# A change to a kernel

A Trainium2 kernel in raw Bass. Each change is traced through the code before it is run; then its result is given, and at the end why.

## The inputs

From the reference program:

~~~python
kernel_name = 'mk_hybrid_d1_jaxref_r8_27f811'
~~~

The reference program's inputs, by name, type and shape:

~~~text
L0_attn_a_x: float32 [8, 256, 128]
L0_attn_a_w_in_g: float32 [384, 128]
L0_attn_a_b_in_g: float32 [384]
L0_attn_a_w_out_g: float32 [128, 128]
L0_attn_a_b_out_g: float32 [128]
L0_attn_a_w_in_l: float32 [384, 128]
L0_attn_a_b_in_l: float32 [384]
L0_attn_a_w_out_l: float32 [128, 128]
L0_attn_a_b_out_l: float32 [128]
L0_attn_a_w_f: float32 [128, 256]
L0_attn_a_b_f: float32 [128]
L0_attn_b_w_qkv: float32 [128, 512]
L0_attn_b_b_qkv: float32 [512]
L0_attn_b_w_g: float32 [128, 256]
L0_attn_b_b_g: float32 [256]
L0_attn_b_w_p: float32 [256, 128]
L0_attn_b_b_p: float32 [128]
L0_ffn_cn_w1: float32 [128, 128]
L0_ffn_cn_b1: float32 [128]
L0_ffn_cn_w2: float32 [128, 64]
L0_ffn_cn_b2: float32 [64]
L0_ffn_cn_w3: float32 [64, 32]
L0_ffn_cn_b3: float32 [32]
L0_ffn_cn_w4: float32 [32, 1]
L0_ffn_cn_b4: float32 [1]
L0_ffn_gc_w1: float32 [128, 64]
L0_ffn_gc_b1: float32 [64]
L0_ffn_gc_w2: float32 [64, 32]
L0_ffn_gc_b2: float32 [32]
L0_ffn_gc_w3: float32 [32, 1]
L0_ffn_gc_b3: float32 [1]
L0_ffn_adaptive_range: float32 [1]
~~~

## The kernel

This version passes the check below. Parts that the changes do not touch are left out, as marked.

~~~python
from contextlib import ExitStack
import concourse.bass as bass
from concourse import mybir
F32 = mybir.dt.float32
F32R = mybir.dt.float32r
ALU = mybir.AluOpType
ACT = mybir.ActivationFunctionType
AX_X = mybir.AxisListType.X
P = 128
BATCH, SEQ, E = 8, 256, 128
TOK = BATCH * SEQ
TILES = TOK // P
UT = 512
UNITS = TOK // UT
TPU = UT // P
EPS = 1e-5
AH, AD = 16, 8
AG, AJ = 4, 4
# ... lines 19 to 22 left out
def columns(spec):
    at, out = 0, {}
    for name, width in spec:
# ... lines 26 to 28 left out
W_ATT, W_ATT_N = columns([
    ("in_l", 3 * E), ("in_g", 3 * E), ("b_in_l", 2), ("b_in_g", 2),
    ("out_g", E), ("out_l", E), ("f_g", E), ("f_l", E), ("b_v_g", P), ("b_v_l", P), ("b_out_g", P), ("b_out_l", P), ("b_f", E)])
W_REST, W_REST_N = columns([
# ... lines 33 to 37 left out
CONST, CONST_N = columns([
    ("ident", P), ("cos_q", SEQ), ("sin_q", SEQ), ("cos_k", SEQ), ("sin_k", SEQ),
    ("heads", 2 * E), ("causal", P), ("mean", 32), ("spread", 4 * P), ("centre", P), ("sign", 1)])
class Chain:
    def __init__(self, eng, sem):
        self.eng, self.sem, self.n = eng, sem, 0
    def after(self, ins):
        self.n += 1
        ins.then_inc(self.sem, 1)
        self.eng.wait_ge(self.sem, self.n)
def layernorm_buffers(nc, ctx):
    sb = lambda name, shape: ctx.enter_context(nc.sbuf_tensor(f"ln_{name}", shape, F32))
    return {"xn": sb("xn", [P, TILES, E]), "xt": sb("xt", [P, TOK]), "stats": sb("stats", [P, TILES, 6]),
            "mv": sb("mv", [P, TILES, 2]), "std": sb("std", [P, TILES]), "rstd": sb("rstd", [P, TILES]),
            "shift": sb("shift", [P, TILES]),
            "eps": sb("eps", [P, 1])}
class LayerNorm:
    def __init__(self, nc, ctx, mem, tag):
        def sem(name):
            return ctx.enter_context(nc.semaphore(f"{tag}_{name}"))
        self.nc, self.x_res, self.bank = nc, mem["x_res"], None
        self.ident = mem["const"][:, CONST["ident"][0]:CONST["ident"][0] + P]
        ln = mem["ln"]
        self.xn, self.xt, self.stats, self.mv = ln["xn"], ln["xt"], ln["stats"], ln["mv"]
        self.std, self.rstd, self.shift, self.eps = ln["std"], ln["rstd"], ln["shift"], ln["eps"]
# ... lines 63 to 84 left out
    def normalise(self, act, u):
        act.wait_ge(self.rstd_ready, u + 1)
        for i in range(TPU * u, TPU * (u + 1)):
            self.nc.scalar.activation(self.xn[:, i, :], self.x_res[:, i, :], ACT.Identity,
                                      scale=self.rstd[:, i:i + 1], bias=self.shift[:, i:i + 1]
                                      ).then_inc(self.xn_ready, 1)
    def normalise_on_vector(self, dve, chain, u):
# ... lines 92 to 95 left out
        for i in range(TPU * u, TPU * (u + 1)):
            nc.vector.tensor_scalar(self.xn[:, i, :], self.x_res[:, i, :], self.mv[:, i, 0:1],
                                    self.rstd[:, i:i + 1], ALU.subtract, ALU.mult).then_inc(self.xn_ready, 1)
    def deviation(self, act, u):
        tiles = slice(TPU * u, TPU * (u + 1))
        act.wait_ge(self.var_ready, u + 1)
        self.nc.scalar.activation(self.std[:, tiles], self.mv[:, tiles, 1], ACT.Sqrt, bias=self.eps[:, 0:1]
                                  ).then_inc(self.std_ready, 1)
# ... lines 104 to 108 left out
    def copy(self, act, u):
        act.wait_ge(self.turned, u + 1)
        self.nc.scalar.copy(self.xt[:, UT * u:UT * (u + 1)], self.bank(u)[:, :]).then_inc(self.xt_ready, 1)
KINDS = "lg"
A_UNITS = 2 * UNITS
BATCHES = TOK // SEQ
HALVES = 2 * BATCHES
HT = UT // 2
EARLY = ("proj",)
def unit_of(v):
# ... lines 119 to 173 stand in the diff
    events, quads = attention_events()
    first_quad = [sum(quads[:v]) for v in range(HALVES + 1)]
    pair_keys, keys = [], []
    for e in events:
        if e[0] == "weights":
            keys += [("w", "g"), ("w", "l")]
            pair_keys.append(("bias",))
        elif e[0] in ("max", "fuse"):
# ... lines 182 to 184 left out
        elif e[0] in ("xt", "proj", "shift", "next_xt"):
# ... lines 186 to 188 left out
    filled = {key: n + 1 for n, key in enumerate(key for key in keys if key[0] not in ("xt", "next_xt"))}
    pair_filled = {key: n + 1 for n, key in enumerate(pair_keys)}
    exp_count = {("st", *e[1:]): n + 1 for n, e in enumerate(e for e in events if e[0] == "exp")}
    max_count = {e: n + 1 for n, e in enumerate(e for e in events if e[0] == "max")}
    with ExitStack() as ctx:
        def sb(name, shape, dt=F32):
            return ctx.enter_context(nc.sbuf_tensor(name, shape, dt))
        def ps(name, shape):
            return ctx.enter_context(nc.psum_tensor(name, shape, F32))
# ... lines 198 to 211 stand in the diff
        den = sb("a_den", [P, AH * UT // P])
        rec = sb("a_rec", [P, AH * UT // P])
        o_rec = sb("a_o_rec", [P, UT])
# ... lines 215 to 220 stand in the diff
        ln.bank = lambda u: work[use[("xt", u)] % 3]
# ... lines 222 to 229 stand in the diff
        bias_ready = sem("bias_ready")
        bias_added = sem("bias_added")
        work_mm = sem("work_mm")
# ... lines 233 to 240 stand in the diff
        mrow_placed = sem("mrow_placed")
        probs_ready = sem("probs_ready")
        pv_done = sem("pv_done")
        o_evacuated = sem("o_evacuated")
        o_stored, r_stored = sem("o_stored"), sem("r_stored")
        val_loaded, den_loaded, rec_loaded = sem("val_loaded"), sem("den_loaded"), sem("rec_loaded")
        rec_ready = sem("rec_ready")
        o_scaled = sem("o_scaled")
# ... lines 249 to 252 left out
        def in_bank(eng, key):
            eng.wait_ge(work_mm, filled[key])
# ... lines 255 to 258 left out
        def read(key):
            kind = key[0]
            if kind == "proj":
                _, u, part = key
# ... lines 263 to 267 left out
            return {"xt": ln.xt_ready, "next_xt": ln_next.xt_ready, "shift": mrow_ready}[kind], key[1] + 1
        def emptied(key):
            if key[0] == "max":
                return max_done, max_count[key]
            return (bias_ready, 1) if key[0] == "bias" else (x_done, key[1] + 1)
        @block.sync
        def _(sp):
# ... lines 275 to 330 stand in the diff
                    if b >= 1:
                        sp.wait_ge(val_loaded, 32 * b)
                        sp.wait_ge(den_loaded, 32 * b)
                    sp.dma_start(dram["o"].rearrange("a p t -> p a t"), o_raw[:, :, :]).then_inc(o_stored, 16)
                elif e[0] == "o_load":
# ... lines 336 to 346 stand in the diff
                    b = e[1]
                    sp.wait_ge(rec_ready, b + 1)
                    if b >= 1:
                        sp.wait_ge(rec_loaded, 16 * b)
                    sp.dma_start(dram["r"], rec[:, :]).then_inc(r_stored, 16)
# ... lines 352 to 357 stand in the diff
        def _(pool):
            nc.gpsimd.memset(ln.eps[:, :], EPS).then_inc(eps_set, 1)
            for i in range(4):
                nc.gpsimd.memset(vx[i][:, :, :, :], 0.0).then_inc(pool_chain, 1)
                pool.wait_ge(pool_chain, 1 + i)
                for g in range(AG):
                    last = nc.gpsimd.memset(vx[i][:, :, 4 * g:4 * g + 4, 24 + g], 1.0)
                last.then_inc(zeroed, 1)
            for e in events:
                if e[0] == "biases":
                    pool.wait_ge(bias_ready, 1)
                    pool.wait_ge(ln.xn_ready, TILES)
# ... lines 370 to 372 left out
                elif e[0] == "scale":
# ... lines 374 to 376 left out
                    if b >= 2:
                        pool.wait_ge(pair_mm, pair_filled[("fuse", b - 2)])
                    nc.gpsimd.tensor_tensor(o_nrm[b % 2][:, :], o_val[:, :], o_rec[:, :], ALU.mult
                                            ).then_inc(o_scaled, 1)
        @block.vector
        def _(dve):
            chain = Chain(dve, dve_chain)
# ... lines 384 to 390 stand in the diff
                    ln.normalise_on_vector(dve, chain, e[1])
                elif e[0] == "next_stats":
                    dve.wait_ge(x_done, 2 * e[1] + 2)
                    ln_next.statistics(chain, e[1])
                elif e[0] == "next_norm":
                    ln_next.normalise_on_vector(dve, chain, e[1])
                elif e[0] == "proj" and e[2] != "v":
# ... lines 398 to 409 stand in the diff
                    nc.vector.tensor_tensor(bias[:, :], bank[:, 0:E], wa[:, col("b_f")], ALU.add).then_inc(bias_ready, 1)
                elif e[0] == "max":
                    _, v, c, pair = e
                    bank = in_pair(dve, e)
                    most = mx[:, :, :].rearrange("p (t j) g -> p j g t", j=AJ)[:, 2 * pair:2 * pair + 2]
                    if kind_of(v) == "g":
                        nc.vector.tensor_reduce(most[:, :, c, :], bank[:, :].rearrange("p (j t k) -> p j t k", j=2, t=2),
                                                AX_X, ALU.max).then_inc(max_done, 1)
                    else:
                        nc.vector.tensor_reduce(most[:, :, 2 * c:2 * c + 2, :],
                                                bank[:, :].rearrange("p (j g t k) -> p j g t k", j=2, g=2, t=2),
                                                AX_X, ALU.max).then_inc(max_done, 1)
                elif e[0] == "minus":
                    v = e[1]
# ... lines 424 to 431 stand in the diff
                elif e[0] == "r_store":
                    b = e[1]
                    dve.wait_ge(den_loaded, 32 * (b + 1))
                    if b >= 1:
                        dve.wait_ge(r_stored, 16 * b)
                    nc.vector.reciprocal(rec[:, :], den[:, :]).then_inc(rec_ready, 1)
                elif e[0] == "fuse":
                    b = e[1]
                    bank = in_pair(dve, e)
                    dve.wait_ge(bias_added, 1)
                    xs = x_res[:, 2 * b:2 * b + 2, :].rearrange("p i e -> p (i e)")
                    nc.vector.tensor_tensor(xs, bank[:, 0:SEQ], xs, ALU.add).then_inc(x_done, 1)
# ... lines 444 to 454 stand in the diff
                    ln_next.copy(act, e[1])
                elif e[0] == "proj" and e[2] != "v":
# ... lines 457 to 468 stand in the diff
                    bank = in_bank(act, e)
                    act.wait_ge(zeroed, 1 + u % 4)
                    if u >= 4:
                        act.wait_ge(pv_done, first_quad[4 * (u // 2 - 2) + 2 + u % 2 + 1])
                    for g in range(AG):
                        off = 8 * (g % 3)
                        ins = nc.scalar.copy(
                            vx[u % 4][:, :, 4 * g:4 * g + 4, off:off + 8],
                            bank[:, :].rearrange("p (t g j d) -> p t g j d", t=TPU, g=AG, j=AJ)[:, :, g, :, :])
                    ins.then_inc(v_ready, 1)
                elif e[0] == "weights":
                    for n, k in enumerate("gl"):
                        bank = in_bank(act, ("w", k))
                        nc.scalar.copy(w_out[k][:, :], bank[:, 0:E]).then_inc(w_ready, 1)
                elif e[0] == "shift":
# ... lines 484 to 490 stand in the diff
                    n = first_quad[v] + c
                    bank = in_bank(act, ("st", v, c, j))
                    if n >= 3:
                        act.wait_ge(pv_done, n - 2)
                    nc.scalar.activation(probs[n % 3][:, 512 * j:512 * (j + 1)], bank[:, :],
                                         ACT.Exp, scale=A_SCALE).then_inc(probs_ready, 1)
                elif e[0] == "evac":
                    v = e[1]
# ... lines 499 to 504 stand in the diff
        @block.tensor
        def _(pe):
            def fill(key):
                n = use[key]
                if n >= 3:
                    pe.wait_ge(*read(keys[n - 3]))
                return work[n % 3]
            def fill_pair(key):
                n = pair_use[key]
                if n >= 2:
# ... lines 515 to 553 stand in the diff
                u, b = unit_of(v), v // 2 % 2
                n = first_quad[v] + c
                pe.wait_ge(probs_ready, 4 * n + 4)
# ... lines 557 to 582 left out
            pe.wait_ge(ident_loaded, 16)
            taken = False
            for e, following in zip(events, events[1:] + [("end",)]):
                if taken:
                    taken = False
                elif e[0] == "xt":
                    fill(e)
                    ln.turn(pe, e[1])
                elif e[0] == "next_xt":
                    fill(e)
                    ln_next.turn(pe, e[1])
# ... lines 594 to 600 stand in the diff
                    if part == "v":
                        for t in range(TPU):
# ... lines 603 to 609 stand in the diff
                    for k in "gl":
                        bank = fill(("w", k))
                        pe.matmul(bank[:, 0:E], wa[:, col("out_" + k)], wa[:, col("f_" + k)], start=True, stop=True
                                  ).then_inc(work_mm, 1)
                    bank = fill_pair(("bias",))
                    pe.wait_ge(w_ready, 2)
                    for n, k in enumerate("gl"):
                        pe.matmul(bank[:, 0:E], wa[:, col("b_out_" + k)], wa[:, col("f_" + k)],
                                  start=(n == 0), stop=False)
                        ins = pe.matmul(bank[:, 0:E], wa[:, col("b_v_" + k)], w_out[k][:, :],
# ... lines 620 to 623 left out
                    scores_and_maxima(None, [e, following] if taken else [e])
                elif e[0] == "shift":
                    v = e[1]
# ... lines 627 to 633 stand in the diff
                    taken = following[0] == "max"
                    scores_and_maxima(e, [following] if taken else [])
                elif e[0] == "pv":
                    outputs(*e[1:])
                elif e[0] == "fuse":
                    b = e[1]
                    bank = fill_pair(e)
                    pe.wait_ge(o_scaled, b + 1)
# ... lines 642 to 648 left out
def coupled_events():
    def slot(i, n, k, m):
        c, d = 2 * k, 2 * k + 1
        ev = [("tanh", c, m), ("tanh", d, m), ("l2", i, n), ("zc", k, m), ("c", c, m), ("c", d, m), ("zcopy", k, m)]
# ... lines 653 to 656 left out
    ev = [("a", 0), ("a", 1), ("g1", 0, 0), ("g1", 1, 0), ("ctx",), ("l2", 0, 0), ("a", 2), ("glob", 0), ("g2", 0, 0),
# ... lines 658 to 667 left out
def coupled_stage(nc, mem, tag, out, ln, ln_next):
    events = coupled_events()
    done, seen = {}, {}
    for e in events:
        seen[e[0]] = seen.get(e[0], 0) + 1
        done[e] = seen[e[0]]
    with ExitStack() as ctx:
        def sb(name, shape):
            return ctx.enter_context(nc.sbuf_tensor(f"{tag}_{name}", shape, F32))
        def ps(name, shape):
            return ctx.enter_context(nc.psum_tensor(f"{tag}_{name}", shape, F32))
        def sem(name):
            return ctx.enter_context(nc.semaphore(f"{tag}_{name}"))
        x_res, w, const = mem["x_res"], mem["w_rest"], mem["const"]
# ... lines 682 to 742 left out
        def _(dve):
            chain = Chain(dve, dve_chain)
# ... lines 745 to 750 left out
            for e in events:
# ... lines 752 to 764 left out
                if e[0] == "c":
                    _, t, n = e
                    dve.wait_ge(t_ready, done[("tanh", t, n)])
                    for b in range(2):
                        cols = slice(SEQ * b, SEQ * (b + 1))
# ... lines 770 to 827 left out
        def _(act):
# ... lines 829 to 831 left out
            for e in events:
# ... lines 833 to 848 left out
                elif e[0] == "glob":
# ... lines 850 to 854 left out
                    else:
                        nc.scalar.activation(tg[:, :], pg[:, 2 * BATCH:3 * BATCH], ACT.Tanh, bias=hg3[:, 0:1],
                                             scale=0.5).then_inc(glob_act, 1)
# ... lines 858 to 869 left out
                elif e[0] == "alpha":
                    u = e[1]
                    act.wait_ge(ab_ready, u // 2 + 1)
                    for k in range(TPU):
                        n, t = TPU * u + k, TPU * (u % 2) + k
                        ins = nc.scalar.activation(axn[:, n, :], ln.xn[:, n, :], ACT.Copy,
                                                   scale=ab[u // 2][:, 4, t:t + 1])
# ... lines 877 to 952 left out
def retention_events():
    ev = []
    for u in range(UNITS + 1):
        after = {}
        if u > 0:
            after = {1: [("var", u - 1)], 2: [("rec", u - 1)],
# ... lines 959 to 974 left out
def retention_stage(nc, mem, ln, ln_next):
    with ExitStack() as ctx:
        def sb(name, shape):
            return ctx.enter_context(nc.sbuf_tensor(f"r_{name}", shape, F32))
        def ps(name, shape):
            return ctx.enter_context(nc.psum_tensor(f"r_{name}", shape, F32))
        def sem(name):
            return ctx.enter_context(nc.semaphore(f"r_{name}"))
        x_res, w, const = mem["x_res"], mem["w_rest"], mem["const"]
# ... lines 984 to 1008 left out
        filled = {key: n + 1 for n, key in enumerate(mine)}
        ln_next.bank = lambda u: work[use[("next_xt", u)] % 3]
        centred = sem("centred")
        zeroed = sem("zeroed")
        work_mm = sem("work_mm")
# ... lines 1014 to 1026 left out
        rec_ready = sem("rec_ready")
# ... lines 1028 to 1036 left out
        def read(key):
            kind = key[0]
# ... lines 1039 to 1083 left out
        def _(dve):
            chain = Chain(dve, dve_chain)
# ... lines 1086 to 1176 left out
        def _(pe):
            def fill(key):
                if use[key] >= 3:
                    pe.wait_ge(*read(keys[use[key] - 3]))
                return work[use[key] % 3]
            for key, src in ((("w_v",), "vt"), (("b_v",), "b_v")):
# ... lines 1183 to 1186 left out
                ins.then_inc(work_mm, 1)
            for u in range(UNITS):
                cols = slice(UT * u, UT * (u + 1))
                for k in ("q", "qs", "k", "ks"):
                    pe.matmul(fill((k, u))[:, :], wcol(k), ln.xt[:, cols], start=True, stop=True).then_inc(work_mm, 1)
                pe.wait_ge(centred, 1)
                for half in range(2):
# ... lines 1194 to 1198 left out
                    ins.then_inc(work_mm, 1)
                for hg in range(HG):
                    pe.matmul(fill((f"g{hg}", u))[:, :], wcol("gate")[:, P * hg:P * (hg + 1)], ln.xt[:, cols],
                              start=True, stop=True).then_inc(work_mm, 1)
            for e in events:
                if e[0] == "kt":
# ... lines 1205 to 1210 left out
                    ins.then_inc(work_mm, 1)
# ... lines 1212 to 1222 left out
                elif e[0] == "u":
# ... lines 1224 to 1230 left out
                    ins.then_inc(work_mm, 1)
# ... lines 1232 to 1249 left out
                elif e[0] == "var":
# ... lines 1251 to 1258 left out
                    ins.then_inc(work_mm, 1)
                elif e[0] == "spread":
                    _, u, hg = e
                    bank = fill(e)
                    pe.wait_ge(rec_ready, u + 1)
# ... lines 1264 to 1267 left out
                    ins.then_inc(work_mm, 1)
                elif e[0] == "proj":
                    u = e[1]
                    bank = fill(e)
# ... lines 1272 to 1274 left out
                            ins = pe.matmul(bank[:, P * t:P * (t + 1)], gated[hg][:, P * t:P * (t + 1)],
                                            wcol(f"p{hg}"), start=(hg == 0), stop=(hg == HG - 1))
                    ins.then_inc(work_mm, 1)
                elif e[0] == "next_xt":
# ... lines 1279 to 1287 stand in the diff
        mem = {
            "x_res": ctx.enter_context(nc.sbuf_tensor("x_res", [P, TILES, E], F32)),
            "w_att": ctx.enter_context(nc.sbuf_tensor("w_att", [P, W_ATT_N], F32)),
            "w_rest": ctx.enter_context(nc.sbuf_tensor("w_rest", [P, W_REST_N], F32)),
            "const": ctx.enter_context(nc.sbuf_tensor("const", [P, CONST_N], F32)),
            "rest_loaded": ctx.enter_context(nc.semaphore("rest_loaded")),
        }
        mem["ln"] = layernorm_buffers(nc, ctx)
        ln = [LayerNorm(nc, ctx, mem, f"ln{i}") for i in range(4)]
# ... lines 1297 to 1300 left out
def _constants():
    import numpy as np
    aux = np.zeros((2, 2, 8, UT), np.float32)
# ... lines 1304 to 1313 left out
    scale = scale_vec[None, :].astype(np.float64) ** (pos[:, None].astype(np.float64) / 512.0)
# ... lines 1315 to 1325 left out
    const = np.zeros((P, CONST_N), np.float32)
    def put(name, a):
        at, n = CONST[name]
# ... lines 1329 to 1347 left out
        at, n = spec[name]
# ... lines 1349 to 1351 left out
def kernel(**inputs):
# ... lines 1353 to 1361 left out
    rows = np.concatenate([order[:3].transpose(1, 0, 2).reshape(-1), order[3].reshape(-1)])
# ... lines 1363 to 1380 left out
    rest = _pack(W_REST, W_REST_N, {
# ... lines 1382 to 1390 left out
    aux, const = _constants()
    nc = _bacc.Bacc("TRN2", target_bir_lowering=False, num_devices=1)
    arrays = {"x": a["a_x"].reshape(TOK, E), "w_att": att, "w_rest": rest, "aux": aux, "const": const}
    ins = {n: nc.dram_tensor("in_" + n, v.shape, F32, kind="ExternalInput").ap() for n, v in arrays.items()}
# ... lines 1395 to 1398 left out
~~~

## The check

Each version is built for the chip and then run in the instruction-level simulator with its race detector on. The run must end, and the outputs must be finite and agree with the reference within bounds. A version can fail by a data race, a semaphore race, a deadlock, NaN or inf, wrong values, a read of memory that it has not written, or a refusal by the build. The simulator fills memory that was never written with NaN and refuses most reads of bytes that still belong to an earlier tile.

## Change 1, to the kernel above

~~~diff
--- before.py
+++ after.py
@@ -119,55 +119,79 @@
     return 2 * (v // 4) + v % 2
 def kind_of(v):
     return KINDS[v % 2]
+RING = 3
+LEAD = 7
+def slot_of(v):
+    return RING * (v % 2) + v // 2 % RING
+def placed(v):
+    n = v // (2 * RING)
+    return 16 * (6 * (n + 1) + n)
 def attention_events():
     quads = [4 if kind_of(v) == "g" else 2 for v in range(HALVES)]
+    steps = [(v, c) for v in range(HALVES) for c in range(quads[v])]
     more = {}
-    add = lambda v, c, *ev: more.setdefault((v, c), []).extend(ev)
+    add = lambda n, *ev: more.setdefault(n, []).extend(ev)
+    first = [sum(quads[:v]) for v in range(HALVES + 1)]
     for p in range(1, UNITS):
-        add(p - 1, 0, ("normalise", p), ("xt", p))
-        add(4 * (p - 1), 1, ("proj", 2 * p, "k"), ("proj", 2 * p, "q"))
-        add(4 * (p - 1) + 1, 0, ("proj", 2 * p, "v"), ("load", 4 * p), ("proj", 2 * p + 1, "k"))
-        add(4 * (p - 1) + 1, 1, ("proj", 2 * p + 1, "q"), ("proj", 2 * p + 1, "v"), ("load", 4 * p + 1))
-        add(4 * (p - 1) + 3, 0, ("load", 4 * p + 2))
-        add(4 * p, 0, ("load", 4 * p + 3))
-    add(1, 2, ("weights",))
-    add(3, 1, ("biases",))
+        at = first[4 * (p - 1)]
+        add(at, ("proj", 2 * p, "k"))
+        add(at + 1, ("proj", 2 * p, "q"))
+        add(at + 2, ("proj", 2 * p, "v"), ("parts", 4 * p))
+        add(at + 3, ("proj", 2 * p + 1, "k"))
+        add(at + 4, ("proj", 2 * p + 1, "q"), ("parts", 4 * p + 1))
+        add(at + 5, ("proj", 2 * p + 1, "v"))
+        add(at + 6, ("parts", 4 * p + 2))
+        add(at + 8, ("parts", 4 * p + 3))
+    for p in range(2, UNITS):
+        add(2 * p - 2, ("normalise", p))
+        add(2 * p - 1, ("xt", p))
+    add(4, ("weights",))
+    add(5, ("biases",))
     for v in range(HALVES):
-        add(v, quads[v] - 1, ("evac", v))
+        add(first[v + 1] - 1, ("evac", v))
     for b in range(BATCHES):
-        add(2 * b + 2, 0, ("o_store", b))
-        add(2 * b + 2, 1, ("o_load", b))
-        add(2 * b + 3, 1, ("r_store", b))
-        add(2 * b + 3, 2, ("r_load", b))
-        add(2 * b + 3, 3, ("scale", b))
-        add(2 * b + 4, 1, ("fuse", b))
-    maxima = lambda v: [("max", v, c, pair) for c in range(quads[v]) for pair in range(2)]
-    ev = [("xt", 0)] + [("proj", 0, part) for part in "kqv"] + [("load", 0)]
-    ev += [("proj", 1, part) for part in "kqv"] + [("load", 1), ("load", 2), ("load", 3)]
-    ev += maxima(0) + [("minus", 0), ("shift", 0)] + maxima(1) + [("minus", 1), ("shift", 1)]
-    steps = [(v, c) for v in range(HALVES) for c in range(quads[v])]
-    ev += [("st", 0, 0, 0), ("st", 0, 0, 1)]
+        done = first[2 * b + 2] - 1
+        add(done, ("o_store", b))
+        add(done + 1, ("o_load", b))
+        add(done + 2, ("r_store", b))
+        add(done + 3, ("r_load", b), ("scale", b))
+        add(done + 5, ("fuse", b))
+    pairs_of = lambda quad: [("max", *quad, 1), ("max", *quad, 0)]
+    ev = [("xt", 0), ("proj", 0, "k"), ("proj", 0, "q"), ("parts", 0), ("aux",), ("dev", 1), ("proj", 1, "k"), ("proj", 1, "q"),
+          ("parts", 1), ("parts", 2), ("parts", 3), ("rest",), ("dev", 2), ("dev", 3), ("proj", 0, "v"), ("normalise", 1), ("xt", 1),
+          ("proj", 1, "v")]
+    for n, quad in enumerate(steps[:6]):
+        if n == 5:
+            ev += [e for couple in zip([("st", 0, 0, 0), ("st", 0, 0, 1)], pairs_of(quad)) for e in couple]
+        else:
+            ev += pairs_of(quad)
+        if quad[1] == quads[quad[0]] - 1:
+            ev += [("minus", quad[0]), ("shift", quad[0])]
     for n, (v, c) in enumerate(steps):
-        ahead = [("max", v + 2, c, 1 - pair) for pair in range(2)] if v + 2 < HALVES else [None, None]
-        after = [("st", *steps[n + 1], pair) for pair in range(2)] if n + 1 < len(steps) else [None, None]
+        ahead = steps[6:LEAD + 1] if n == 0 else steps[n + LEAD:n + LEAD + 1]
+        couples = [("st", *steps[n + 1], pair) for pair in range(2)] if n + 1 < len(steps) else [None, None]
         ev += [("exp", v, c, j) for j in range(4)]
         if n > 0:
-            ev += more.pop(steps[n - 1], [])
-        for part, couple in enumerate(zip(after, ahead)):
-            ev += [e for e in couple if e]
+            ev += more.pop(n - 1, [])
+        for part in range(2):
+            ev += [couples[part]] if couples[part] else []
+            ev += [pairs_of(ahead[0])[part]] if ahead else []
             if part == 0 and n > 0 and steps[n - 1][1] < quads[steps[n - 1][0]] - 1:
                 ev.append(("pv", *steps[n - 1], 1))
+        for quad in ahead[1:]:
+            ev += pairs_of(quad)
         ev.append(("pv", v, c, 0))
         if c == quads[v] - 1:
             ev.append(("pv", v, c, 1))
-        if c == quads[v] - 1 and v + 2 < HALVES:
-            ev.append(("minus", v + 2))
-            more.setdefault((v, c), []).insert(0, ("shift", v + 2))
+        for quad in ahead:
+            if quad[1] == quads[quad[0]] - 1:
+                ev.append(("minus", quad[0]))
+                more.setdefault(n, []).insert(0, ("shift", quad[0]))
     tail = [ev_ for key in sorted(more) for ev_ in more[key]]
     last = UNITS - 1
     early = [("next_stats", p) for p in range(last)] + [("next_norm", p) for p in range(last)]
     early += [("next_xt", p) for p in range(last)]
-    at = tail.index(("evac", HALVES - 1)) + 1
+    at = tail.index(("o_store", BATCHES - 1)) + 1
     ev += tail[:at] + early + tail[at:] + [("next_stats", last), ("next_norm", last), ("next_xt", last)]
     return ev, quads
 def attention_stage(nc, mem, dram, x_in, ln, ln_next):
@@ -198,14 +222,14 @@
         def sem(name):
             return ctx.enter_context(nc.semaphore(name))
         x_res, wa, const = mem["x_res"], mem["w_att"], mem["const"]
-        qst = [sb(f"a_qst{i}", [P, AG, UT], F32R) for i in range(2)]
-        kst = [sb(f"a_kst{i}", [P, AG, UT], F32R) for i in range(2)]
+        qst = sb("a_qst", [P, 2 * RING, AG, HT], F32R)
+        kst = sb("a_kst", [P, 2 * RING, AG, HT], F32R)
         vx = [sb(f"a_vx{i}", [P, TPU, AH, 32]) for i in range(4)]
         probs = [sb(f"a_probs{i}", [P, 2048]) for i in range(3)]
-        hi = {k: sb(f"a_{k}hi", [P, UT], F32R) for k in "kq"}
-        lo = {k: sb(f"a_{k}lo", [P, UT], F32R) for k in "kq"}
+        hi = {(k, kind): sb(f"a_{k}hi_{kind}", [P, UT], F32R) for k in "kq" for kind in KINDS}
+        lo = {(k, kind): sb(f"a_{k}lo_{kind}", [P, UT], F32R) for k in "kq" for kind in KINDS}
         mx = sb("a_mx", [P, 2 * AJ, AG])
-        ml = sb("a_ml", [P, 2 * AJ, 2, AG], F32R)
+        ml = sb("a_ml", [P, 2, 2, AJ * AG], F32R)
         mrow = sb("a_mrow", [32, HT], F32R)
         o_raw = sb("a_o_raw", [P, 2, UT])
         o_val = sb("a_o_val", [P, UT])
@@ -215,6 +239,7 @@
         o_nrm = [sb(f"a_o_nrm{i}", [P, UT]) for i in range(2)]
         w_out = {k: sb(f"a_w_out_{k}", [P, E]) for k in KINDS}
         bias = sb("a_bias", [P, E])
+        b_in = sb("a_b_in", [P, 4])
         pairs = [ps(f"a_pair{i}", [P, 1024]) for i in range(2)]
         work = [ps(f"a_work{i}", [P, 512]) for i in range(3)]
         pv_bank = ps("a_pv", [P, 512])
@@ -222,8 +247,9 @@
         ln_next.bank = lambda u: work[use[("next_xt", u)] % 3]
         xt = ln.xt
         x_loaded = [sem(f"x_loaded{p}") for p in range(UNITS)]
-        ident_loaded, w_loaded, w_out_loaded, aux_set = (
-            sem(n) for n in ("ident_loaded", "w_loaded", "w_out_loaded", "aux_set"))
+        ident_loaded, w_loaded, w_out_loaded = (sem(n) for n in ("ident_loaded", "w_loaded", "w_out_loaded"))
+        marks_set = sem("marks_set")
+        marks_loaded = [sem(f"marks_loaded_{kind}") for kind in KINDS]
         eps_set = sem("eps_set")
         zeroed = sem("zeroed")
         w_ready = sem("w_ready")
@@ -233,8 +259,7 @@
         pair_mm = sem("pair_mm")
         max_done = sem("max_done")
         hi_ready, lo_ready = sem("hi_ready"), sem("lo_ready")
-        parts_stored = sem("parts_stored")
-        qk_loaded = [sem(f"qk_loaded{i}") for i in range(4)]
+        parts_placed = [sem(f"parts_placed{i}") for i in range(2 * RING)]
         v_ready = sem("v_ready")
         ml_ready = sem("ml_ready")
         mrow_ready = sem("mrow_ready")
@@ -275,56 +300,61 @@
             x_tiles = x_in.rearrange("(i p) e -> p i e", p=P)
             load_x = lambda p: sp.dma_start(x_res[:, TPU * p:TPU * (p + 1), :], x_tiles[:, TPU * p:TPU * (p + 1), :]
                                             ).then_inc(x_loaded[p], 16)
+            stack_row = 2 * RING * AG * HT
+            def at_row(stack, row, slot):
+                first = stack[row:row + 1, slot, 0, 0:1].bitcast(F32)
+                return first.tensor, first.offset
+            def load_marks(kind):
+                for which, stack in enumerate((kst, qst)):
+                    marks = dram["marks"][kind, which]
+                    sp.dma_start(bass.AP(*at_row(stack, 3, RING * kind), [[4 * stack_row, AJ * AD], [HT, RING * AG], [1, HT]]).bitcast(F32),
+                                 bass.AP(marks.tensor, marks.offset, [[UT, AJ * AD], [0, RING * AG], [1, HT]])
+                                 ).then_inc(marks_loaded[kind], 16)
             load_x(0)
+            aux, marks = dram["aux"], dram["marks"]
+            for src, dst, n in ((0, 0, 1), (1, 4, 1), (2, 1, 3), (5, 5, 3)):
+                sp.dma_start(bass.AP(marks.tensor, marks.offset + UT * dst, [[AJ * AD * UT, 4], [AD * UT, AJ], [1, n * UT]]),
+                             bass.AP(aux.tensor, aux.offset + UT * src, [[AD * UT, 4], [0, AJ], [1, n * UT]])).then_inc(marks_set, 16)
             sp.dma_start(const[:, 0:P], dram["const"][:, 0:P]).then_inc(ident_loaded, 16)
             first = W_ATT["out_g"][0]
             sp.dma_start(wa[:, 0:first], dram["w_att"][:, 0:first]).then_inc(w_loaded, 16)
-            for p in range(1, UNITS):
+            at, n = W_ATT["b_in_l"][0], W_ATT_N
+            for j in range(AJ):
+                sp.dma_start(b_in[32 * j:32 * j + 32, :], bass.AP(dram["w_att"].tensor, dram["w_att"].offset + 8 * j * n + at, [[n, AD], [32 * n, AG], [1, 4]])
+                             ).then_inc(w_loaded, 16)
+            load_x(1)
+            sp.wait_ge(marks_set, 64)
+            load_marks(0)
+            for p in range(2, UNITS):
                 load_x(p)
-            for kind in range(2):
-                for which in range(2):
-                    dst = dram["parts"][kind][which].rearrange("(h r) t -> h r t", r=32)[:, 24:32, :]
-                    src = dram["aux"][kind, which]
-                    sp.dma_start(dst, bass.AP(src.tensor, src.offset, [[0, AH], [UT, 8], [1, UT]])
-                                 ).then_inc(aux_set, 16)
             for e in events:
-                if e[0] == "proj" and e[2] != "v":
-                    _, u, k = e
-                    n = "kq".index(k)
-                    if u >= 2 and n == 0:
-                        for b in range(2):
-                            sp.wait_ge(qk_loaded[2 * b + u % 2], 32 * (u // 2))
-                    sp.wait_ge(hi_ready, 2 * u + n + 1)
-                    sp.wait_ge(lo_ready, 2 * u + n + 1)
-                    scratch = dram["parts"][u % 2][n].rearrange("(h r) t -> h r t", r=32)
-                    for part, r in zip((("hi", "lo", "hi"), ("hi", "hi", "lo"))[n], range(3)):
-                        src = (hi if part == "hi" else lo)[k]
-                        sp.dma_start(scratch[:, 8 * r:8 * r + 8, :], src[:, :].bitcast(F32)
-                                     ).then_inc(parts_stored, 16)
-                elif e[0] == "load":
+                if e[0] == "aux":
+                    load_marks(1)
+                elif e[0] == "parts":
                     v = e[1]
-                    u, b = unit_of(v), v // 2 % 2
-                    cols = slice(HT * b, HT * (b + 1))
-                    sp.wait_ge(parts_stored, 96 * (u + 1))
-                    if v < 4:
-                        sp.wait_ge(aux_set, 64)
-                    else:
-                        sp.wait_ge(work_mm, filled[("st", v - 4, quads[v - 4] - 1, 3)])
-                    for which, stack in enumerate((kst, qst)):
-                        sp.dma_start(stack[u % 2][:, :, cols].bitcast(F32),
-                                     dram["parts"][u % 2][which].rearrange("(g p) t -> p g t", p=P)[:, :, cols]
-                                     ).then_inc(qk_loaded[v % 4], 16)
-                    if v == 2:
-                        sp.dma_start(wa[:, first:], dram["w_att"][:, first:]).then_inc(w_out_loaded, 16)
-                        sp.dma_start(const[:, P:], dram["const"][:, P:]).then_inc(mem["rest_loaded"], 16)
-                        sp.dma_start(mem["w_rest"][:, :], dram["w_rest"]).then_inc(mem["rest_loaded"], 16)
+                    u, b, slot = unit_of(v), v // 2 % 2, slot_of(v)
+                    if v >= 2 * RING:
+                        sp.wait_ge(work_mm, filled[("st", v - 2 * RING, quads[v] - 1, 3)])
+                        zeros = dram["marks"][0, 1, 0]
+                        sp.dma_start(bass.AP(*at_row(qst, 3, slot), [[16 * stack_row, 2 * AJ], [HT, AG], [1, HT]]).bitcast(F32),
+                                     bass.AP(zeros.tensor, zeros.offset, [[0, 2 * AJ], [0, AG], [1, HT]])
+                                     ).then_inc(parts_placed[slot], 16)
+                    for n, (k, stack) in enumerate((("k", kst), ("q", qst))):
+                        sp.wait_ge(lo_ready, 2 * u + n + 1)
+                        for part, r in zip((("hi", "lo", "hi"), ("hi", "hi", "lo"))[n], range(3)):
+                            src = (hi if part == "hi" else lo)[k, kind_of(v)]
+                            sp.dma_start(bass.AP(*at_row(stack, r, slot), [[4 * stack_row, AJ * AD], [HT, AG], [1, HT]]).bitcast(F32),
+                                         src[:, HT * b:HT * (b + 1)].bitcast(F32)
+                                         ).then_inc(parts_placed[slot], 16)
+                elif e[0] == "rest":
+                    sp.dma_start(wa[:, first:], dram["w_att"][:, first:]).then_inc(w_out_loaded, 16)
+                    sp.dma_start(const[:, P:], dram["const"][:, P:]).then_inc(mem["rest_loaded"], 16)
+                    sp.dma_start(mem["w_rest"][:, :], dram["w_rest"]).then_inc(mem["rest_loaded"], 16)
                 elif e[0] == "shift":
                     v = e[1]
-                    cols = slice(HT * (v // 2 % 2), HT * (v // 2 % 2 + 1))
                     sp.wait_ge(mrow_ready, v + 1)
-                    for j in range(AJ):
-                        sp.dma_start(qst[v % 2][32 * j + 24:32 * j + 26, :, cols].bitcast(F32),
-                                     mrow[8 * j:8 * j + 8, :].bitcast(F32)).then_inc(mrow_placed, 16)
+                    sp.dma_start(bass.AP(*at_row(qst, 3, slot_of(v)), [[16 * stack_row, 2 * AJ], [HT, AG], [1, HT]]).bitcast(F32),
+                                 mrow[:, :].bitcast(F32)).then_inc(mrow_placed, 16)
                 elif e[0] == "o_store":
                     b = e[1]
                     sp.wait_ge(o_evacuated, 2 * b + 2)
@@ -336,11 +366,13 @@
                     b = e[1]
                     sp.wait_ge(o_stored, 16 * (b + 1))
                     if b >= 1:
-                        sp.wait_ge(o_scaled, b)
+                        sp.wait_ge(rec_ready, b)
                     o, part = dram["o"].tensor, UT // 8
                     for dst, at, rows in ((den[0:96, :], 24 * UT, [[32 * UT, AJ], [UT, 3], [1, UT]]),
                                           (den[96:P, :], (P + 27) * UT, [[32 * UT, AJ], [part, 8], [1, part]])):
                         sp.dma_start(dst, bass.AP(o, at, rows)).then_inc(den_loaded, 16)
+                    if b >= 1:
+                        sp.wait_ge(o_scaled, b)
                     for dst, at, n in ((o_val[0:96, :], 0, 24), (o_val[96:P, :], P * UT, 8)):
                         sp.dma_start(dst, bass.AP(o, at, [[32 * UT, AJ], [UT, n], [1, UT]])).then_inc(val_loaded, 16)
                 elif e[0] == "r_store":
@@ -352,6 +384,8 @@
                 elif e[0] == "r_load":
                     b = e[1]
                     sp.wait_ge(r_stored, 16 * (b + 1))
+                    if b >= 1:
+                        sp.wait_ge(o_scaled, b)
                     sp.dma_start(o_rec[:, :], bass.AP(dram["r"].tensor, 0, [[UT, AH], [0, 8], [1, UT]])
                                  ).then_inc(rec_loaded, 16)
         @block.gpsimd
@@ -384,7 +418,7 @@
             for p in range(UNITS):
                 dve.wait_ge(x_loaded[p], 16)
                 ln.statistics(chain, p)
-                if p == 1:
+                if p == 0:
                     ln.normalise_on_vector(dve, chain, 0)
             for e in events:
                 if e[0] == "normalise":
@@ -398,12 +432,14 @@
                     _, u, k = e
                     bank = in_bank(dve, e)
                     dve.wait_ge(hi_ready, 2 * u + "kq".index(k) + 1)
-                    if u >= 1:
-                        dve.wait_ge(parts_stored, 96 * u)
-                    at = W_ATT["b_in_" + kind_of(u)][0] + (1 if k == "k" else 0)
+                    if u >= 2:
+                        for b in range(2):
+                            v = 4 * (u // 2 - 1) + u % 2 + 2 * b
+                            dve.wait_ge(parts_placed[slot_of(v)], placed(v))
+                    at = 2 * (u % 2) + (1 if k == "k" else 0)
                     nc.vector.scalar_tensor_tensor(
-                        out=lo[k][:, :], in0=bank[:, :], scalar=wa[:, at:at + 1],
-                        in1=hi[k][:, :].bitcast(F32), op0=ALU.add, op1=ALU.subtract).then_inc(lo_ready, 1)
+                        out=lo[k, kind_of(u)][:, :], in0=bank[:, :], scalar=b_in[:, at:at + 1],
+                        in1=hi[k, kind_of(u)][:, :].bitcast(F32), op0=ALU.add, op1=ALU.subtract).then_inc(lo_ready, 1)
                 elif e[0] == "weights":
                     bank = in_pair(dve, ("bias",))
                     dve.wait_ge(w_out_loaded, 16)
@@ -424,8 +460,9 @@
                     dve.wait_ge(max_done, max(max_count[("max", v, quads[v] - 1, pair)] for pair in range(2)))
                     if v >= 1:
                         dve.wait_ge(mrow_ready, v)
-                    chain.after(nc.vector.tensor_scalar(ml[:, :, 0, :], mx[:, :, :], -1.0, None, ALU.mult))
-                    nc.vector.scalar_tensor_tensor(out=ml[:, :, 1, :], in0=mx[:, :, :], scalar=-1.0,
+                    most = mx[:, :, :].rearrange("p (t j) g -> p t (j g)", t=2)
+                    chain.after(nc.vector.tensor_scalar(ml[:, :, 0, :], most, -1.0, None, ALU.mult))
+                    nc.vector.scalar_tensor_tensor(out=ml[:, :, 1, :], in0=most, scalar=-1.0,
                                                    in1=ml[:, :, 0, :].bitcast(F32), op0=ALU.mult,
                                                    op1=ALU.subtract).then_inc(ml_ready, 1)
                     dve.wait_ge(ml_ready, v + 1)
@@ -444,11 +481,13 @@
         @block.scalar
         def _(act):
             act.wait_ge(eps_set, 1)
-            for u in range(UNITS):
-                ln.deviation(act, u)
+            nc.scalar.activation(ln.shift[:, 0:1], ln.eps[:, :], ACT.Sqrt)
+            ln.deviation(act, 0)
             for e in events:
                 if e[0] == "xt":
                     ln.copy(act, e[1])
+                elif e[0] == "dev":
+                    ln.deviation(act, e[1])
                 elif e[0] == "next_norm":
                     ln_next.deviation(act, e[1])
                 elif e[0] == "next_xt":
@@ -457,12 +496,13 @@
                     _, u, k = e
                     bank = in_bank(act, e)
                     if u == 0:
-                        act.wait_ge(w_loaded, 16)
-                    else:
-                        act.wait_ge(parts_stored, 96 * u)
-                        act.wait_ge(lo_ready, 2 * u)
-                    at = W_ATT["b_in_" + kind_of(u)][0] + (1 if k == "k" else 0)
-                    nc.scalar.activation(hi[k][:, :], bank[:, :], ACT.Identity, bias=wa[:, at:at + 1]
+                        act.wait_ge(w_loaded, 80)
+                    if u >= 2:
+                        for b in range(2):
+                            v = 4 * (u // 2 - 1) + u % 2 + 2 * b
+                            act.wait_ge(parts_placed[slot_of(v)], placed(v))
+                    at = 2 * (u % 2) + (1 if k == "k" else 0)
+                    nc.scalar.activation(hi[k, kind_of(u)][:, :], bank[:, :], ACT.Identity, bias=b_in[:, at:at + 1]
                                          ).then_inc(hi_ready, 1)
                 elif e[0] == "proj":
                     u = e[1]
@@ -484,7 +524,7 @@
                     v = e[1]
                     bank = in_bank(act, e)
                     if v >= 1:
-                        act.wait_ge(mrow_placed, 64 * v)
+                        act.wait_ge(mrow_placed, 32 * v)
                     nc.scalar.copy(mrow[:, :], bank[0:32, 0:HT]).then_inc(mrow_ready, 1)
                 elif e[0] == "exp":
                     _, v, c, j = e
@@ -499,6 +539,7 @@
                     at = HT * (v % 2)
                     act.wait_ge(pv_done, first_quad[v + 1])
                     if v >= 2:
+                        act.wait_ge(den_loaded, 32 * (v // 2))
                         act.wait_ge(o_stored, 16 * (v // 2))
                     nc.scalar.copy(o_raw[:, :, at:at + HT], pv_bank[:, :].rearrange("p (a t) -> p a t", a=2)
                                    ).then_inc(o_evacuated, 1)
@@ -515,39 +556,39 @@
                     pe.wait_ge(*emptied(pair_keys[n - 2]))
                 return pairs[n % 2]
             def steps_of(v, c):
-                u, b = unit_of(v), v // 2 % 2
                 if kind_of(v) == "g":
-                    return [(c, HT * b + P * t, HT * b, HT) for t in range(2)]
-                return [(2 * c + g, HT * b + P * t, HT * b + P * t, P) for g in range(2) for t in range(2)]
-            def score_matmul(out, left, right, pair, i, n, step):
+                    return [(c, P * t, 0, HT) for t in range(2)]
+                return [(2 * c + g, P * t, P * t, P) for g in range(2) for t in range(2)]
+            def score_matmul(out, left, right, v, pair, i, n, step):
                 g, at, first, width = step
+                slot = slot_of(v)
                 rows = slice(32 * (2 * pair + i), 32 * (2 * pair + i) + 32)
-                return pe.matmul(out[:, width * n:width * (n + 1)], left[rows, g, at:at + P],
-                                 right[rows, g, first:first + width], start=True, stop=True)
+                return pe.matmul(out[:, width * n:width * (n + 1)], left[rows, slot, g, at:at + P],
+                                 right[rows, slot, g, first:first + width], start=True, stop=True)
             def scores_and_maxima(st, maxima):
                 tasks, last = [], []
                 if st:
                     _, v, c, pair = st
                     if c == 0 and pair == 0:
-                        pe.wait_ge(mrow_placed, 64 * (v + 1))
-                    u = unit_of(v)
+                        pe.wait_ge(mrow_placed, 32 * (v + 1))
                     for i in range(2):
-                        tasks.append((fill(("st", v, c, 2 * pair + i)), kst[u % 2], qst[u % 2], pair, i, steps_of(v, c), work_mm))
+                        tasks.append((fill(("st", v, c, 2 * pair + i)), kst, qst, v, pair, i, steps_of(v, c), work_mm))
                 for n, e in enumerate(maxima):
                     _, v, c, pair = e
                     bank = fill_pair(e)
                     if c == 0:
-                        pe.wait_ge(qk_loaded[v % 4], 32 * (v // 4 + 1))
-                    u = unit_of(v)
+                        pe.wait_ge(parts_placed[slot_of(v)], placed(v))
+                        if v < 2:
+                            pe.wait_ge(marks_loaded[v], 32)
                     for i in range(2):
-                        tasks.append((bank[:, 512 * i:512 * (i + 1)], qst[u % 2], kst[u % 2], pair, i, steps_of(v, c),
+                        tasks.append((bank[:, 512 * i:512 * (i + 1)], qst, kst, v, pair, i, steps_of(v, c),
                                       pair_mm if i == 1 else None))
                 for k in range(4):
-                    for out, left, right, pair, i, steps, signal in tasks:
+                    for out, left, right, v, pair, i, steps, signal in tasks:
                         if k * len(steps) % 4:
                             continue
                         n = k * len(steps) // 4
-                        ins = score_matmul(out, left, right, pair, i, n, steps[n])
+                        ins = score_matmul(out, left, right, v, pair, i, n, steps[n])
                         if n == len(steps) - 1 and signal is not None:
                             ins.then_inc(signal, 1)
             def outputs(v, c, half):
@@ -594,7 +635,7 @@
                 elif e[0] == "proj":
                     _, u, part = e
                     at = W_ATT["in_" + kind_of(u)][0] + E * "qkv".index(part)
-                    pe.wait_ge(w_loaded, 16)
+                    pe.wait_ge(w_loaded, 80)
                     pe.wait_ge(ln.xt_ready, u // 2 + 1)
                     first = UT * (u // 2)
                     bank = fill(e)
@@ -603,7 +644,8 @@
                             ins = pe.matmul(bank[:, P * t:P * (t + 1)], xt[:, first + P * t:first + P * (t + 1)],
                                             wa[:, at:at + E], start=True, stop=True)
                     else:
-                        ins = pe.matmul(bank[:, :], wa[:, at:at + E], xt[:, first:first + UT], start=True, stop=True)
+                        columns = wa[:, at:at + E].rearrange("p (g r) -> p r g", g=AG)
+                        ins = pe.matmul(bank[:, :], columns, xt[:, first:first + UT], start=True, stop=True)
                     ins.then_inc(work_mm, 1)
                 elif e[0] == "weights":
                     pe.wait_ge(w_out_loaded, 16)
@@ -627,7 +669,7 @@
                     bank = fill(e)
                     pe.wait_ge(ml_ready, v + 1)
                     for t in range(2):
-                        src = ml[:, AJ * t:AJ * (t + 1), :, :].rearrange("p j r g -> p (j r g)").bitcast(F32)
+                        src = ml[:, t, :, :].rearrange("p r n -> p (r n)").bitcast(F32)
                         ins = pe.transpose(bank[0:32, P * t:P * (t + 1)], src, ln.ident)
                     ins.then_inc(work_mm, 1)
                 elif e[0] == "st":
@@ -1279,9 +1321,8 @@
                     fill(e)
                     ln_next.turn(pe, e[1])
 def build(nc, ins, out):
-    parts = nc.dram_tensor("scratch_parts", (2, 2, AH * 32, UT), F32, kind="Internal").ap()
     dram = dict(ins)
-    dram["parts"] = [[parts[kind, which] for which in range(2)] for kind in range(2)]
+    dram["marks"] = nc.dram_tensor("scratch_marks", (2, 2, AJ * AD, UT), F32, kind="Internal").ap()
     dram["o"] = nc.dram_tensor("scratch_o", (2, P, UT), F32, kind="Internal").ap()
     dram["r"] = nc.dram_tensor("scratch_r", (P, AH * UT // P), F32, kind="Internal").ap()
     with ExitStack() as ctx:
~~~

### Trace

Step 1. Hunks in order.
- Events: `RING = 3`, `slot_of`, `placed`, a reordered event list with "aux", "dev", "parts" and "rest" in it, and a lookahead of `LEAD = 7` quads.
- Buffers: `qst`/`kst` become one six-slot tensor each; `hi`/`lo` are keyed by kind; `ml` becomes `[P, 2, 2, AJ * AG]`; `b_in` is new.
- Semaphores: `aux_set`, `parts_stored` and `qk_loaded` go; `marks_set`, `marks_loaded` and `parts_placed` come in.
- SP: marks built in DRAM, parts written straight into the stacks, the shift placement reduced to one DMA, extra waits in `o_load` and `r_load`.
- DVE: order of the first normalise, bias from `b_in`, `ml` order.
- ACT: `deviation` split by events, waits on `parts_placed`, `mrow_placed` at `32 * v`, one more wait in "evac".
- PE: slot indexing, `mrow_placed` at `32 * (v + 1)`, `w_loaded` at 80, permuted weight columns, transpose of the new `ml`.
- build: `scratch_parts` replaced by `scratch_marks`.

Step 2. Sizes. TOK = 2048, UNITS = 4, BATCHES = 8, HALVES = 16. KINDS is "lg", so even v is "l" with 2 quads and odd v is "g" with 4. The first six steps are (0,0), (0,1), (1,0), (1,1), (1,2), (1,3). The stacks are 6*4*256*4 = 24 KiB per partition each, 48 KiB against 32 before, and `hi`/`lo` add 8 KiB. The width of `w_rest` is left out, so no total can be formed.

Step 3. Do the `parts_placed` counts agree? For v < 6 a "parts" event issues six DMAs: 96 = `placed(v)` with n = 0. For v = 6 to 11, one zeros DMA and six parts raise it to 96 + 112 = 208 = 16*(12+1). For v = 12 to 15 it is 16*(18+2) = 320 = 208 + 112. Each wait asks for the full sum, so no partial count satisfies it. v and v+6 share parity and slot, and "parts" for v >= 6 first waits on `filled[("st", v - 2 * RING, quads[v] - 1, 3)]`. These counts agree.

Step 4. Is the projection layout consistent? `"p (g r) -> p r g"` puts channel 32g+r on output partition 4r+g. Each parts DMA walks destination partitions part+4r, then g, then 256 columns, and its source walks partitions 4r+g. With r = 8j+d the destination is 32j+4d+part, inside head j's 32 rows. Only the leading dimension steps partitions, which is what the Trainium skill's DMA page requires of SBUF-side patterns. Marks take offset 3: partition 32j+4d+3.

Step 5. Are the marks all written before use? The copies (0→0, 1), (1→4, 1), (2→1, 3) and (5→5, 3) cover rows 0 to 7, raise `marks_set` by 4*16 = 64, and SP waits for 64 before `load_marks(0)`. Each kind gets two DMAs, 32, which PE awaits for v = 0 and v = 1. The left-out lines give the aux values.

Step 6. `w_loaded`: one weight DMA and four `b_in` DMAs make 80, and both PE and ACT ask for 80. `b_in` partition 32j+4d+g reads row 32g+8j+d, matching step 4. This closes.

Step 7. Is `hi`/`lo` reuse guarded? Unit 2 waits on v = 4*0+0+2b, that is halves 0 and 2, unit 0's two halves, at `placed(v)`. Those DMAs are readers of `hi["k","l"]` and the rest. Unit 7 waits on v = 9 and 11, the halves of unit 5. The guard is right on both ACT and DVE.

Step 8. Shift placement. The old SP code ran `for j in range(AJ):` with one DMA of 16 each, so 64 per shift, and consumers waited 64*v and 64*(v+1). The new SP code is one statement with no loop around it:
`sp.dma_start(bass.AP(*at_row(qst, 3, slot_of(v)), [[16 * stack_row, 2 * AJ], [HT, AG], [1, HT]]).bitcast(F32), mrow[:, :].bitcast(F32)).then_inc(mrow_placed, 16)`.
So v shifts give 16*v. The consumers ask for more: ACT has `act.wait_ge(mrow_placed, 32 * v)` and PE has `pe.wait_ge(mrow_placed, 32 * (v + 1))`. Does anything else increment `mrow_placed`? No printed line does; the zeros DMA counts on `parts_placed[slot]`.

Step 9. Follow it by event order. In the opening loop n = 1 emits ("minus", 0), ("shift", 0). ACT copies for v = 0 with no `mrow_placed` wait, raises `mrow_ready` to 1, SP issues its one DMA, and `mrow_placed` reaches 16. At n = 5 the list holds ("st", 0, 0, 0) before ("minus", 1), ("shift", 1). PE reaches that st with c = 0 and pair = 0 and waits for `mrow_placed` >= 32. The next 16 can only come from SP's shift 1, which waits for `mrow_ready` >= 2. That needs ACT's copy from the bank, which waits for PE's transposes of shift 1. Those lie behind the blocked st in PE's own stream. Even if PE had gone on, ACT's shift 1 waits for 32*1 while the count is 16. The cycle does not depend on timing.

Step 10. Does the same DMA also carry wrong rows? `ml` is transposed as `"p r n -> p (r n)"`, so mrow partition is 16r+4j+g. The DMA's destination block q = 2j+r takes source rows 4q to 4q+3, in order j, r. For q = 1 the destination is head row j = 0, r = 1, and the source is j = 1, r = 0. The orders differ, so shifts go to wrong heads. The shift is constant along the keys, so a softmax would partly hide it; in any case this matters only after the hang.

Step 11. Remaining places. The early `rec_ready` wait in `o_load` protects `den` against the DVE reciprocal of b-1, and `o_scaled` protects `o_val`; `r_load` gains `o_scaled` for `o_rec`. "evac" for v >= 2 waits `den_loaded` 32*(v//2) and `o_stored`, both posted for earlier b. The dummy Sqrt reads `ln.eps` after `eps_set` and writes `ln.shift[:, 0:1]`; who else writes `shift` is left out.

Step 12. Weighing. The certain fault is steps 8 and 9: 16 increments per shift against waits of 32, with PE stopped at the first score of half 0 on every schedule. The row order of step 10 would come later, and nothing before the stop showed a race or an illegal operand. The forecast is that PE, ACT and SP wait on each other for ever.

Verdict before the run: it deadlocks (chance of passing: 3 in 100).

### Result

The version was refused by the build.

~~~text
AssertionError: matmul: the stationary operand (lhsT) lowers to [[1924, 128], [1, 32], [32, 4]], which must be a [K, M] pattern with exactly one free dimension (got 3 dims including the partition dim); slice or rearrange lhsT so its free dims merge (the compiler back end: "RHS AP can only have one free dimension")
  line 1437, in kernel: build(nc, ins, out)
  line 1338, in build: attention_stage(nc, mem, dram, ins["x"], ln[0], ln[1])
  line 546, in attention_stage: @block.tensor
  line 648, in _: ins = pe.matmul(bank[:, :], columns, xt[:, first:first + UT], start=True, stop=True)
~~~

## Trying a fix

The message prints lhsT: 1924 is `W_ATT_N`, stepping 128 partitions; `[1, 32], [32, 4]` are r and g of `"p (g r) -> p r g"`. Column 4r+g lies at 32g+r, so the two free dimensions cannot merge. Change 1's `columns` line set this off; step 4 checked only its order. The q and k columns must lie permuted beforehand. Reordering `att` on the host keeps `b_in` and every parts DMA, and takes no SBUF. Steps 8 to 10 hold: `mrow` order r, j, g needs two DMAs, which post 32. A further printed fault: fill of `("st", 0, 0, 3)` awaits `exp` of j = 0, which ACT runs after `("shift", 1)`, whose transposes follow that fill on PE. The second st must follow that shift.

~~~diff
--- before.py
+++ after.py
@@ -163,9 +163,10 @@
     for n, quad in enumerate(steps[:6]):
         if n == 5:
-            ev += [e for couple in zip([("st", 0, 0, 0), ("st", 0, 0, 1)], pairs_of(quad)) for e in couple]
+            ev += [("st", 0, 0, 0)] + pairs_of(quad)
         else:
             ev += pairs_of(quad)
         if quad[1] == quads[quad[0]] - 1:
             ev += [("minus", quad[0]), ("shift", quad[0])]
+    ev.append(("st", 0, 0, 1))
     for n, (v, c) in enumerate(steps):
         ahead = steps[6:LEAD + 1] if n == 0 else steps[n + LEAD:n + LEAD + 1]
@@ -354,6 +355,7 @@
                     v = e[1]
                     sp.wait_ge(mrow_ready, v + 1)
-                    sp.dma_start(bass.AP(*at_row(qst, 3, slot_of(v)), [[16 * stack_row, 2 * AJ], [HT, AG], [1, HT]]).bitcast(F32),
-                                 mrow[:, :].bitcast(F32)).then_inc(mrow_placed, 16)
+                    for r in range(2):
+                        sp.dma_start(bass.AP(*at_row(qst, 3 + 16 * r, slot_of(v)), [[32 * stack_row, AJ], [HT, AG], [1, HT]]).bitcast(F32),
+                                     mrow[16 * r:16 * r + 16, :].bitcast(F32)).then_inc(mrow_placed, 16)
                 elif e[0] == "o_store":
                     b = e[1]
@@ -645,6 +647,5 @@
                                             wa[:, at:at + E], start=True, stop=True)
                     else:
-                        columns = wa[:, at:at + E].rearrange("p (g r) -> p r g", g=AG)
-                        ins = pe.matmul(bank[:, :], columns, xt[:, first:first + UT], start=True, stop=True)
+                        ins = pe.matmul(bank[:, :], wa[:, at:at + E], xt[:, first:first + UT], start=True, stop=True)
                     ins.then_inc(work_mm, 1)
                 elif e[0] == "weights":
@@ -1430,4 +1431,10 @@
         "bq": column(b_q), "bk": column(b_k), "bqs": column(b_q[swap]), "bks": column(b_k[swap]),
         "bg": column(a["r_b_g"]), "b_v": np.concatenate([down(b_v[:P]), down(b_v[P:])], 1), "b_p": spread(a["r_b_p"])})
+    turned = np.arange(W_ATT_N)
+    for kind in KINDS:
+        for part in range(2):
+            at = W_ATT["in_" + kind][0] + E * part
+            turned[at:at + E] = turned[at:at + E].reshape(AG, E // AG).T.reshape(-1)
+    att = np.ascontiguousarray(att[:, turned])
     aux, const = _constants()
     nc = _bacc.Bacc("TRN2", target_bir_lowering=False, num_devices=1)
~~~

The stationary operand becomes one run of 128 columns, already in the order that `b_in` and the parts DMAs expect. Two placements per shift give the awaited 32 and match head to head. With shift 1 between the two first score events, each bank's reader can be reached. The risks are that `att` is likely, but not visibly, a numpy array, and that the left-out lines hide a race, for example over `ln.shift`. A pass is somewhat likelier than not. Chance of passing: 66 in 100.

The patched version passed the check.

The pass confirms the build and the values; the patched version was not run on a chip. Reordering `att` cures the refusal. "must lie permuted beforehand" and "must follow that shift" overstate: four DMAs for each part, one per g, with `b_in` and the counts changed to match, would also serve, and shift 1 could follow the exps. The claimed st cycle rests on left-out key lines; no run tested either extra hunk alone. The last opening maximum loses its interleaving with the second st.

## Why change 1 failed

Outside DoubleRow, a stationary operand must lower to exactly one free dimension, a rule that, for this matmul, comes from the message. These two free dims merge only if the outer step equals the inner step times its count, and 1 is not 32*4. The replaced line passed the plain slice `wa[:, at:at + E]`, which meets it. Python raises the refusal while the tensor block is traced, so no semaphore wait plays a part.

On a chip. The build refuses this version, so no program exists and nothing reaches a chip.

The trace in hindsight. Step 4 proved the channel map but left open whether a matmul accepts that view as lhsT; step 12 then said that nothing before the stop showed an illegal operand. That was false, since this lhsT comes before the stop, and the result was a refusal and not the hang that step 12 forecast. The "v" branch beside it has `wa` as the moving operand and a plain slice of `xt` as lhsT, so it gave no precedent.

Steps 8 and 9 hold by the printed lines, though the refusal kept them from being run: 16 per shift against `32 * v` and `32 * (v + 1)`. The patched version issues two DMAs per shift, which match those waits and also mend step 10's row order.

Step 9 passed over a second likely cycle, with four st banks in a ring of three ahead of ("shift", 1). The patched version places that shift between the two st events.

To carry over. When a change feeds a rearranged view to a matmul as lhsT, write its [step, count] pairs and check that the free dims merge into one, before checking that the permutation is right.
